# Set-up hand-over into the block loop: which queues issue the third token tile's load and the first gates broadcast, and where the tensor engine runs the first expert chunk

A Trainium2 kernel in raw Bass, reviewed for correctness before it was run.

## The reference

~~~python
import numpy as np
import jax
import jax.numpy as jnp
def _softmax(x, axis=-1):
    return jax.nn.softmax(x, axis=axis)
def _gelu(x):
    return jax.nn.gelu(x, approximate=True)
def _silu(x):
    return jax.nn.silu(x)
def _sigmoid(x):
    return jax.nn.sigmoid(x)
def _layernorm(x, axis=-1, eps=1e-05):
    m = jnp.mean(x, axis=axis, keepdims=True)
    v = jnp.var(x, axis=axis, keepdims=True)
    return (x - m) / jnp.sqrt(v + eps)
def _scatter_add(tgt, idx, src, axis=0):
    return tgt.at[idx].add(src)
def _segment_sum(src, seg, n):
    return jax.ops.segment_sum(src, seg, n)
kernel_name = 'mk_cond_resid_d4_seqx_r4_186389'
def setup_inputs(seed: int=0):
    np.random.seed(seed)
    _w = jnp.asarray
    def _rec_inputs():
        import jax
        import jax.numpy as jnp
        _rk = jax.random.key(seed)
        x = -0.0002928 + 1 * jax.random.normal(jax.random.fold_in(_rk, 1), (8, 512, 256), jnp.float32)
        _lenS = 512 - jax.random.randint(jax.random.fold_in(_rk, 7), (8,), 0, max(1, 512 // 4) + 1, jnp.int32)
        _lenS2 = 512 - jax.random.randint(jax.random.fold_in(_rk, 8), (8,), 0, max(1, 512 // 4) + 1, jnp.int32)
        cond_1024 = 0.000887014 + 1.03683 * jax.random.normal(jax.random.fold_in(_rk, 11), (8, 256), jnp.float32)
        return (x, cond_1024)
    x, cond_1024 = _rec_inputs()
    def _L0_cond_setup():
        import jax, jax.numpy as jnp
        import numpy as np
        TOP_K = 2
        N_EXPERTS = 8
        N_SHARED = 1
        EPS = 1e-09
        key = jax.random.key(seed)
        ks = jax.random.split(key, 10)
        B, T, d = (2, 512, 256)
        h_s, h_r, E = (512, 128, N_EXPERTS)
        return {'x': jax.random.normal(ks[0], (B, T, d), jnp.float32), 't_emb': jax.random.normal(ks[1], (B, d), jnp.float32), 'router_w': jax.random.normal(ks[2], (E, d), jnp.float32) * 0.01, 'router_t_w': jax.random.normal(ks[3], (E, d), jnp.float32) * 0.01, 'router_bias': jnp.zeros((E,), jnp.float32), 'sw1': jax.random.normal(ks[4], (h_s, d), jnp.float32) * 0.02, 'sw3': jax.random.normal(ks[5], (h_s, d), jnp.float32) * 0.02, 'sw2': jax.random.normal(ks[6], (d, h_s), jnp.float32) * 0.02, 'rw1': jax.random.normal(ks[7], (E, h_r, d), jnp.float32) * 0.02, 'rw2': jax.random.normal(ks[8], (E, d, h_r), jnp.float32) * 0.02}
    _L0_cond_all = _L0_cond_setup()
    _L0_cond_in = {k: v for k, v in _L0_cond_all.items() if k in ('router_w', 'router_t_w', 'router_bias', 'sw1', 'sw3', 'sw2', 'rw1', 'rw2')}
    del _L0_cond_all
    def _L1_cond_setup():
        import jax, jax.numpy as jnp
        import numpy as np
        INV_SQRT2 = 0.7071067811865476
        key = jax.random.key(seed)
        k1, k2, k3, k4 = jax.random.split(key, 4)
        B, N, d = (8, 1024, 256)
        scale = 1.0 / np.sqrt(d)
        return {'v': jax.random.normal(k1, (B, N, d), dtype=jnp.float32), 'q_pool': jax.random.normal(k2, (B, d), dtype=jnp.float32), 'W1': jax.random.normal(k3, (d, d), dtype=jnp.float32) * scale, 'b1': jnp.zeros((d,), dtype=jnp.float32), 'W2': jax.random.normal(k4, (d, d), dtype=jnp.float32) * scale, 'b2': jnp.zeros((d,), dtype=jnp.float32)}
    _L1_cond_all = _L1_cond_setup()
    _L1_cond_in = {k: v for k, v in _L1_cond_all.items() if k in ('W1', 'b1', 'W2', 'b2')}
    del _L1_cond_all
    def _L2_cond_setup():
        import jax, jax.numpy as jnp
        import numpy as np
        RANK = 8
        LN_EPS = 1e-05
        key = jax.random.key(seed)
        ks = jax.random.split(key, 8)
        B, T, D = (16, 256, 256)
        A = 256
        I = 256
        OUT = D * RANK * 4
        s = 0.02
        return {'x': jax.random.normal(ks[0], (B, T, D), jnp.float32), 'ada_emb': jax.random.normal(ks[1], (B, A), jnp.float32), 'base_up': jax.random.normal(ks[2], (D, D), jnp.float32) * s, 'base_down': jax.random.normal(ks[3], (D, D), jnp.float32) * s, 'ln_gamma': jnp.ones((A,), jnp.float32), 'ln_beta': jnp.zeros((A,), jnp.float32), 'W1': jax.random.normal(ks[4], (A, I), jnp.float32) / np.sqrt(A), 'bias1': jnp.zeros((I,), jnp.float32), 'W2': jax.random.normal(ks[5], (I, OUT), jnp.float32) / np.sqrt(I), 'bias2': jnp.zeros((OUT,), jnp.float32)}
    _L2_cond_all = _L2_cond_setup()
    _L2_cond_in = {k: v for k, v in _L2_cond_all.items() if k in ('base_up', 'base_down', 'ln_gamma', 'ln_beta', 'W1', 'bias1', 'W2', 'bias2')}
    del _L2_cond_all
    def _L3_cond_setup():
        import jax, jax.numpy as jnp
        import numpy as np
        B, T, C = (64, 128, 256)
        key = jax.random.key(seed)
        ks = jax.random.split(key, 17)
        s_in = 1.0 / np.sqrt(C)
        def lin(kw, kb, fan_in):
            s = 1.0 / np.sqrt(fan_in)
            W = jax.random.uniform(kw, (C, fan_in), jnp.float32, -s, s)
            b = jax.random.uniform(kb, (C,), jnp.float32, -s, s)
            return (W, b)
        Wxz, bxz = lin(ks[0], ks[1], C)
        Whz, bhz = lin(ks[2], ks[3], C)
        Wxr, bxr = lin(ks[4], ks[5], C)
        Whr, bhr = lin(ks[6], ks[7], C)
        Wxh, bxh = lin(ks[8], ks[9], C)
        Whh, bhh = lin(ks[10], ks[11], C)
        Whq, bhq = lin(ks[12], ks[13], C)
        X = jax.random.normal(ks[14], (B, T, C), jnp.float32)
        h0 = jax.random.normal(ks[15], (B, C), jnp.float32)
        return {'X': X, 'h0': h0, 'Wxz': Wxz, 'bxz': bxz, 'Whz': Whz, 'bhz': bhz, 'Wxr': Wxr, 'bxr': bxr, 'Whr': Whr, 'bhr': bhr, 'Wxh': Wxh, 'bxh': bxh, 'Whh': Whh, 'bhh': bhh, 'Whq': Whq, 'bhq': bhq}
    _L3_cond_all = _L3_cond_setup()
    _L3_cond_in = {k: v for k, v in _L3_cond_all.items() if k in ('Wxz', 'bxz', 'Whz', 'bhz', 'Wxr', 'bxr', 'Whr', 'bhr', 'Wxh', 'bxh', 'Whh', 'bhh', 'Whq', 'bhq')}
    del _L3_cond_all
    return {'x': x, 'cond_1024': cond_1024, 'L0_cond_router_w': _L0_cond_in['router_w'], 'L0_cond_router_t_w': _L0_cond_in['router_t_w'], 'L0_cond_router_bias': _L0_cond_in['router_bias'], 'L0_cond_sw1': _L0_cond_in['sw1'], 'L0_cond_sw3': _L0_cond_in['sw3'], 'L0_cond_sw2': _L0_cond_in['sw2'], 'L0_cond_rw1': _L0_cond_in['rw1'], 'L0_cond_rw2': _L0_cond_in['rw2'], 'L1_cond_W1': _L1_cond_in['W1'], 'L1_cond_b1': _L1_cond_in['b1'], 'L1_cond_W2': _L1_cond_in['W2'], 'L1_cond_b2': _L1_cond_in['b2'], 'L2_cond_base_up': _L2_cond_in['base_up'], 'L2_cond_base_down': _L2_cond_in['base_down'], 'L2_cond_ln_gamma': _L2_cond_in['ln_gamma'], 'L2_cond_ln_beta': _L2_cond_in['ln_beta'], 'L2_cond_W1': _L2_cond_in['W1'], 'L2_cond_bias1': _L2_cond_in['bias1'], 'L2_cond_W2': _L2_cond_in['W2'], 'L2_cond_bias2': _L2_cond_in['bias2'], 'L3_cond_Wxz': _L3_cond_in['Wxz'], 'L3_cond_bxz': _L3_cond_in['bxz'], 'L3_cond_Whz': _L3_cond_in['Whz'], 'L3_cond_bhz': _L3_cond_in['bhz'], 'L3_cond_Wxr': _L3_cond_in['Wxr'], 'L3_cond_bxr': _L3_cond_in['bxr'], 'L3_cond_Whr': _L3_cond_in['Whr'], 'L3_cond_bhr': _L3_cond_in['bhr'], 'L3_cond_Wxh': _L3_cond_in['Wxh'], 'L3_cond_bxh': _L3_cond_in['bxh'], 'L3_cond_Whh': _L3_cond_in['Whh'], 'L3_cond_bhh': _L3_cond_in['bhh'], 'L3_cond_Whq': _L3_cond_in['Whq'], 'L3_cond_bhq': _L3_cond_in['bhq']}
def reference(x, cond_1024, L0_cond_router_w, L0_cond_router_t_w, L0_cond_router_bias, L0_cond_sw1, L0_cond_sw3, L0_cond_sw2, L0_cond_rw1, L0_cond_rw2, L1_cond_W1, L1_cond_b1, L1_cond_W2, L1_cond_b2, L2_cond_base_up, L2_cond_base_down, L2_cond_ln_gamma, L2_cond_ln_beta, L2_cond_W1, L2_cond_bias1, L2_cond_W2, L2_cond_bias2, L3_cond_Wxz, L3_cond_bxz, L3_cond_Whz, L3_cond_bhz, L3_cond_Wxr, L3_cond_bxr, L3_cond_Whr, L3_cond_bhr, L3_cond_Wxh, L3_cond_bxh, L3_cond_Whh, L3_cond_bhh, L3_cond_Whq, L3_cond_bhq):
    import jax
    import jax.numpy as jnp
    def _L0_cond_ref(x, t_emb, router_w, router_t_w, router_bias, sw1, sw3, sw2, rw1, rw2):
        import jax, jax.numpy as jnp
        import numpy as np
        TOP_K = 2
        N_EXPERTS = 8
        N_SHARED = 1
        EPS = 1e-09
        B, T, C = x.shape
        N = B * T
        x_flat = x.reshape(N, C)
        shared_out = jnp.einsum('nh,dh->nd', jax.nn.silu(x_flat @ sw1.T) * (x_flat @ sw3.T), sw2)
        t_bias = t_emb @ router_t_w.T
        t_bias_flat = jnp.broadcast_to(t_bias[:, None, :], (B, T, N_EXPERTS)).reshape(N, N_EXPERTS)
        s = jax.nn.sigmoid((x_flat @ router_w.T + t_bias_flat).astype(jnp.float32))
        sel_scores = s + router_bias
        _, topk_idx = jax.lax.top_k(sel_scores, TOP_K)
        s_sel = jnp.take_along_axis(s, topk_idx, axis=1)
        denom = jnp.sum(s_sel, axis=1, keepdims=True)
        gates = jnp.where(denom > EPS, s_sel / (denom + EPS), 1.0 / TOP_K).astype(x.dtype)
        combine = jnp.sum(gates[:, :, None] * jax.nn.one_hot(topk_idx, N_EXPERTS, dtype=x.dtype), axis=1)
        H = jax.nn.gelu(jnp.einsum('nd,ehd->enh', x_flat, rw1), approximate=False)
        O = jnp.einsum('enh,edh->end', H, rw2)
        routed_out = jnp.einsum('end,ne->nd', O, combine)
        out = (shared_out + routed_out) / (N_SHARED + TOP_K)
        return out.reshape(B, T, C)
    def _L1_cond_ref(v, q_pool, W1, b1, W2, b2):
        import jax, jax.numpy as jnp
        import numpy as np
        INV_SQRT2 = 0.7071067811865476
        B, N, d = v.shape
        h = jax.nn.silu(q_pool @ W1.T + b1)
        gate = jax.nn.sigmoid(h @ W2.T + b2)[:, None, :]
        levels = int(np.log2(N))
        a = v
        details = []
        for _ in range(levels):
            e, o = (a[:, 0::2], a[:, 1::2])
            details.append((e - o) * INV_SQRT2)
            a = (e + o) * INV_SQRT2
        a = a * gate
        for dc in reversed(details):
            dc = dc * gate
            e = (a + dc) * INV_SQRT2
            o = (a - dc) * INV_SQRT2
            n = e.shape[1]
            a = jnp.stack([e, o], axis=2).reshape(B, 2 * n, d)
        return v + a
    def _L2_cond_ref(x, ada_emb, base_up, base_down, ln_gamma, ln_beta, W1, bias1, W2, bias2):
        import jax, jax.numpy as jnp
        import numpy as np
        RANK = 8
        LN_EPS = 1e-05
        B, T, D = x.shape
        R = RANK
        mu = jnp.mean(ada_emb, axis=-1, keepdims=True)
        var = jnp.mean(jnp.square(ada_emb - mu), axis=-1, keepdims=True)
        c = (ada_emb - mu) / jnp.sqrt(var + LN_EPS) * ln_gamma + ln_beta
        h = jax.nn.gelu(c @ W1 + bias1, approximate=False)
        w = h @ W2 + bias2
        a1, b1, a2, b2 = [t.reshape(B, D, R) for t in jnp.split(w, 4, axis=-1)]
        u = jnp.einsum('btd,bdr->btr', x, a2)
        mid = jnp.einsum('btd,dl->btl', x, base_down) + jnp.einsum('btr,blr->btl', u, b2)
        mid = jax.nn.gelu(mid, approximate=False)
        v = jnp.einsum('blr,btl->btr', b1, mid)
        out = jnp.einsum('btl,kl->btk', mid, base_up) + jnp.einsum('bkr,btr->btk', a1, v)
        return x + out
    def _L3_cond_ref(X, h0, Wxz, bxz, Whz, bhz, Wxr, bxr, Whr, bhr, Wxh, bxh, Whh, bhh, Whq, bhq):
        import jax, jax.numpy as jnp
        import numpy as np
        B, T, C = (64, 128, 256)
        Xz = jnp.einsum('btc,hc->tbh', X, Wxz) + bxz
        Xr = jnp.einsum('btc,hc->tbh', X, Wxr) + bxr
        Xh = jnp.einsum('btc,hc->tbh', X, Wxh) + bxh
        def step(H, xs):
            xz, xr, xh = xs
            Z = jax.nn.sigmoid(xz + H @ Whz.T + bhz)
            R = jax.nn.sigmoid(xr + H @ Whr.T + bhr)
            H_tilda = jnp.tanh(xh + R * H @ Whh.T + bhh)
            H_new = Z * H + (1.0 - Z) * H_tilda
            Y = H_new @ Whq.T + bhq
            return (H_new, Y)
        _, Ys = jax.lax.scan(step, h0, (Xz, Xr, Xh))
        return jnp.transpose(Ys, (1, 0, 2))
    x = x + _L0_cond_ref(x, cond_1024, L0_cond_router_w, L0_cond_router_t_w, L0_cond_router_bias, L0_cond_sw1, L0_cond_sw3, L0_cond_sw2, L0_cond_rw1, L0_cond_rw2)
    x = x + _L1_cond_ref(x, cond_1024, L1_cond_W1, L1_cond_b1, L1_cond_W2, L1_cond_b2)
    x = x + _L2_cond_ref(x, cond_1024, L2_cond_base_up, L2_cond_base_down, L2_cond_ln_gamma, L2_cond_ln_beta, L2_cond_W1, L2_cond_bias1, L2_cond_W2, L2_cond_bias2)
    x = x + _L3_cond_ref(x, cond_1024, L3_cond_Wxz, L3_cond_bxz, L3_cond_Whz, L3_cond_bhz, L3_cond_Wxr, L3_cond_bxr, L3_cond_Whr, L3_cond_bhr, L3_cond_Wxh, L3_cond_bxh, L3_cond_Whh, L3_cond_bhh, L3_cond_Whq, L3_cond_bhq)
    return x
_drawn_inputs = setup_inputs
def setup_inputs(seed=0):
    import zlib
    import numpy as np
    out = dict(_drawn_inputs(seed))
    spreads = {'L0_cond_router_bias': (0.0, 0.768),
     'L1_cond_b1': (0.0, 0.8),
     'L1_cond_b2': (0.0, 0.8),
     'L2_cond_ln_gamma': (1.0, 0.2),
     'L2_cond_ln_beta': (0.0, 0.1),
     'L2_cond_bias1': (0.0, 0.1),
     'L2_cond_bias2': (0.0, 0.1)}
    factors = {'L0_cond_router_w': 8.0,
     'L0_cond_router_t_w': 8.0,
     'L0_cond_sw1': 7.049,
     'L0_cond_sw3': 6.947,
     'L0_cond_sw2': 6.848,
     'L0_cond_rw1': 6.133,
     'L0_cond_rw2': 6.005,
     'L2_cond_base_up': 3.933,
     'L2_cond_base_down': 3.835,
     'L3_cond_Wxz': 200.0,
     'L3_cond_bxz': 200.0,
     'L3_cond_Whz': 200.0,
     'L3_cond_bhz': 200.0,
     'L3_cond_Wxr': 200.0,
     'L3_cond_bxr': 64.0,
     'L3_cond_Whr': 64.0,
     'L3_cond_bhr': 64.0,
     'L3_cond_Wxh': 200.0,
     'L3_cond_bxh': 200.0,
     'L3_cond_Whh': 200.0,
     'L3_cond_bhh': 200.0,
     'L3_cond_Whq': 200.0,
     'L3_cond_bhq': 200.0}
    for name, (base, spread) in spreads.items():
        noise = np.random.default_rng([zlib.crc32(name.encode()), seed]).standard_normal(out[name].shape)
        drawn = base * np.exp(spread * noise) if base else spread * noise
        out[name] = jnp.asarray(drawn.astype(out[name].dtype))
    for name, factor in factors.items():
        out[name] = (out[name] * factor).astype(out[name].dtype)
    return out
~~~

## The kernel before

This version passed the check below.

Parts that the change does not touch are left out, as marked.

~~~python
from contextlib import ExitStack
import numpy as np
import concourse.bass as bass
from concourse import mybir
ALU = mybir.AluOpType
ACT = mybir.ActivationFunctionType
F32 = mybir.dt.float32
BF16 = mybir.dt.bfloat16
F16 = mybir.dt.float16
U32 = mybir.dt.uint32
AX_X = mybir.AxisListType.X
AX_XY = mybir.AxisListType.XY
P = 128
B, T, D = 8, 512, 256
KC = D // P
TOK = P
STEPS = TOK // B
BLOCKS = T // STEPS
HS = 512
EXPERTS, HR = 8, 128
RANK = 8
BR = B * RANK
ADAPT = 4 * RANK * D
HPARTS = 2
W_TOP, S_TOP = 14, 12
X_TOP, F_TOP = 14, 14
PARTS = ((0, 0), (0, 1), (1, 0))
SW1, SW3, RW1 = 0, HS, 2 * HS
X_RUN = 4 * KC * len(PARTS)
Y_RUN = KC * KC * len(PARTS)
TURN = 7
WARM = 7
WARM_CN, WARM_SHARED, WARM_GATED = 1, 4, 4
GATE_OPS = 13
QUADS = P // 32
EARLY = 12 * B
Z, R, H = range(3)
PAIRS = ((2, 1), (3, 0))
SPAN = 32
EPS_GATE, EPS_LN = 1e-9, 1e-5
LEAST_PEAK = 2.0 ** -40
EXPONENT_BITS = 0x7F800000
# ... lines 43 to 52 left out
def build(nc, a, out, gates_dram):
    with ExitStack() as ctx:
        def sb(name, shape, dt=F32):
            return ctx.enter_context(nc.sbuf_tensor(name, shape, dt))
        def ps(name, shape=(P, 512), dt=F32):
            return ctx.enter_context(nc.psum_tensor(name, list(shape), dt))
        def sem(name):
            return ctx.enter_context(nc.semaphore(name))
        sw1 = sb("sw1", [P, KC, HS])
        sw3 = sb("sw3", [P, KC, HS])
        sw2 = sb("sw2", [P, HS // P, D])
        rw1 = sb("rw1", [P, KC, EXPERTS * HR])
        rw2 = sb("rw2", [P, EXPERTS, D])
        rw = sb("rw", [P, KC, EXPERTS])
        rtw = sb("rtw", [P, KC, EXPERTS])
        rbias = sb("rbias", [P, EXPERTS])
        l1w1 = sb("l1w1", [P, KC, D])
        l1w2 = sb("l1w2", [P, KC, D])
# ... lines 71 to 85 left out
        ident = sb("ident", [P, P])
        iota = sb("iota", [P, EXPERTS])
        own = sb("own", [P, 2, TOK])
        cond_tok = sb("cond_tok", [P, KC, TOK])
        condT = cond_tok[:, :, 0:B]
        cond = sb("cond", [B, D])
        tbias = sb("tbias", [P, EXPERTS])
        l1pre = sb("l1pre", [P, KC, B])
        l1sig = sb("l1sig", [P, KC, B])
# ... lines 95 to 103 left out
        a2b1 = sb("a2b1", [P, KC, P])
        xt = sb("xt", [P, 2, KC, TOK])
        xahead = sb("xahead", [P, KC, TOK])
        holder = sb("holder", [P, 1])
        score = sb("score", [P, EXPERTS])
        euler = sb("euler", [P, EXPERTS])
        expn = sb("expn", [P, EXPERTS])
        exp1 = sb("exp1", [P, EXPERTS])
        sg = sb("sg", [P, EXPERTS])
        sel = sb("sel", [P, EXPERTS])
        top8 = sb("top8", [P, 8])
        idx = sb("idx", [P, 8], U32)
        idxf = sb("idxf", [P, 2])
        first = sb("first", [P, EXPERTS])
        chosen = sb("chosen", [P, EXPERTS])
        ssel = sb("ssel", [P, EXPERTS])
        den = sb("den", [P, 4])
        scaled = sb("scaled", [P, EXPERTS])
        comb = sb("comb", [P, 32])
        sig1 = sb("sig1", [P, HS])
# ... lines 124 to 126 left out
        ge = sb("ge", [P, 2, 4 * TOK])
        gates = sb("gates", [P, QUADS, EXPERTS, 32])
        comb_rows = sb("comb_rows", [P, 32])
        x1 = sb("x1", [P, KC, TOK])
        x2 = sb("x2", [P, KC, TOK])
# ... lines 132 to 150 left out
        inv = sb("inv", [P, 5])
        upw = sb("upw", [P, 2, KC, 2 * HS + EXPERTS * HR], F16)
        x16 = sb("x16", [P, 2, 2, KC, TOK], F16)
        upeaks = sb("upeaks", [P, 4])
# ... lines 155 to 194 left out
        y_ps = E47[:, 0:KC * TOK].rearrange("p (k t) -> p k t", k=KC)
        score_ps = (E47[:, KC * TOK:KC * TOK + EXPERTS], gate_z[0][:, 0:EXPERTS])
        l0_ps = E5[:, 0:KC * TOK].rearrange("p (k t) -> p k t", k=KC)
        mid_ps = E5[:, 0:KC * TOK].rearrange("p (k t) -> p k t", k=KC)
# ... lines 199 to 204 left out
        bq_in, ident_in, l1w2_in, abias_in, bias_in, wq_in, wx_scaled, setup_pool, peaks_dve, peaks_pe, scales_done = (
            sem(n) for n in ("bq_in", "ident_in", "l1w2_in", "abias_in", "bias_in", "wq_in", "wx_scaled", "setup_pool", "peaks_dve", "peaks_pe", "scales_done"))
        x_in = [sem("x_in0"), sem("x_in1")]
        wxz_in, wxh_in = sem("wxz_in"), sem("wxh_in")
        stored = sem("stored")
# ... lines 210 to 216 left out
        spread_done = sem("spread_done")
        rows_ready = sem("rows_ready")
        w_scaled = sem("w_scaled")
        bits_set = sem("bits_set")
        comb_out = sem("comb_out")
        l0w3_in, l0o_in, own_in = (sem(n) for n in ("l0w3_in", "l0o_in", "own_in"))
        gates_in = sem("gates_in")
        biases = sem("biases")
        seeded = sem("seeded")
# ... lines 226 to 236 left out
        names = ("scores_done", "a1_done", "a3_done", "ex47_done", "ex03_done", "l0_done",
                 "u_done", "mid_done", "v_done", "l2_done", "y_done",
                 "score_exp", "a1_sig", "score_in", "gating", "sa_done", "gs_done", "pe47_done", "ge47_done", "pe03_done", "ge03_done",
                 "x1_done", "x2_done", "um_done", "g2_done", "vm_done", "x3_done", "out_done")
        (scores_done, a1_done, a3_done, ex47_done, ex03_done, l0_done,
         u_done, mid_done, v_done, l2_done, y_done,
         score_exp, a1_sig, score_in, gating, sa_done, gs_done, pe47_done, ge47_done, pe03_done, ge03_done,
         x1_done, x2_done, um_done, g2_done, vm_done, x3_done, out_done) = (sem(n) for n in names)
        (r_done, z_done, h_done, rg_done, zg_done, ht_done, rh_hi, rh_all, rh_low, zsum_done, zh_done,
         st_hi, st_all, st_low) = (
# ... lines 247 to 254 left out
            return (0, b), b % 2, at, b > 0, 0 <= b < BLOCKS - 1, b < BLOCKS - 2, b < BLOCKS - 3
        def later(m, d):
            return (m[0], m[1] + d)
        @block.sync
        def _(sp):
            def load_x(m, par):
                at = token_start(m)
                sp.dma_start(xt[:, par], a["xT"][:, :, at:at + TOK]).then_inc(x_in[par], 16)
            def load_aw2(i):
                columns = slice(i * RANK * D, (i + 1) * RANK * D)
                sp.dma_start(aw2[:, :, columns], a["aw2"][:, :, columns]).then_inc(ad2_in[i], 16)
            sp.dma_start(cond_tok[:], a["cond_tok"]).then_inc(cond_in, 16)
            sp.dma_start(cond[:], a["cond"]).then_inc(cond_in, 16)
            load_x((0, 0), 0)
            sp.dma_start(sw1[:], a["sw1"]).then_inc(l0w_in, 16)
            sp.dma_start(sw3[:], a["sw3"]).then_inc(l0w3_in, 16)
            sp.dma_start(rw1[:], a["rw1"]).then_inc(l0r_in, 16)
            sp.dma_start(l1w1[:], a["l1w1"]).then_inc(l1_in, 16)
            sp.dma_start(sw2[:], a["sw2"]).then_inc(l0o_in, 16)
            sp.dma_start(l1w2[:], a["l1w2"]).then_inc(l1w2_in, 16)
            sp.dma_start(rw2[:], a["rw2"]).then_inc(l0o_in, 16)
            sp.dma_start(aw1[:], a["aw1"]).then_inc(ad_in, 16)
            for g in range(3):
                sp.dma_start(wh[:, g], a["wh"][g]).then_inc(rec_in, 16)
            load_aw2(2)
            load_aw2(1)
            sp.dma_start(down[:], a["down"]).then_inc(l2_in, 16)
            load_aw2(3)
            load_aw2(0)
            sp.dma_start(up[:], a["up"]).then_inc(up_in, 16)
            sp.dma_start(wx[:, R], a["wx"][R]).then_inc(wxr_in, 16)
            sp.dma_start(wx[:, Z], a["wx"][Z]).then_inc(wxz_in, 16)
            sp.dma_start(wx[:, H], a["wx"][H]).then_inc(wxh_in, 16)
            sp.dma_start(wq[:], a["wq"]).then_inc(wq_in, 16)
            def store(m):
                at = token_start(m)
                sp.wait_ge(out_done, count(m, 1))
                sp.dma_start(out[:, :, at:at + TOK], osb[:]).then_inc(stored, 16)
            def spread_gates(r):
                sp.wait_ge(rows_ready, r)
                sp.wait_ge(gates_in, 16 * (r - 1))
                sp.dma_start(gates_dram, comb_rows[:]).then_inc(comb_out, 16)
                sp.wait_ge(comb_out, 16 * r)
                sp.wait_ge(ge47_done, r)
                sp.wait_ge(ge03_done, r)
                sp.dma_start(gates[:], gates_dram.rearrange("(q e) j -> q e j", q=QUADS)[:, 0:EXPERTS]
                             .partition_broadcast(P)).then_inc(gates_in, 16)
            def body(m, par, has_y, has_l23, has_l0, has_router):
                if m[1] == 0:
                    spread_gates(2)
                if has_router:
                    sp.wait_ge(x1_done, count(later(m, 1), KC))
                    load_x(later(m, 3), 1 - par)
                if has_y:
                    store(later(m, -1))
                if has_router:
                    spread_gates(m[1] + 3)
            blocks(body)
            at = token_start((0, BLOCKS - 1))
            sp.wait_ge(out_done, BLOCKS)
            sp.dma_start(out[:, :, at:at + EARLY], osb[:, :, 0:EARLY]).then_inc(stored, 16)
            sp.wait_ge(out_done, BLOCKS + 1)
            sp.dma_start(out[:, :, at + EARLY:at + TOK], osb[:, :, EARLY:TOK]).then_inc(stored, 16)
            sp.wait_ge(stored, 16 * (BLOCKS + 1))
        @block.gpsimd
        def _(pool):
            pool.dma_start(ident[:], a["ident"]).then_inc(ident_in, 16)
            pool.dma_start(l1b[:], a["l1b"]).then_inc(l1b_in, 16)
            pool.wait_ge(setup_dve, 3)
            pool.tensor_tensor(lnv[:, 2:3], lnv[:, 0:1], lnv[:, 1:2], ALU.pow).then_inc(setup_pool, 1)
            pool.memset(ah[:], 0.0).then_inc(zeroed, 1)
            def exp_scores(m):
                pool.wait_ge(score_in, count(m, 1))
                pool.tensor_tensor(expn[:], euler[:], score[:], ALU.pow).then_inc(score_exp, 1)
            def fit_sum(m):
                pool.wait_ge(xsum_done, fitted(m))
                pool.tensor_scalar(xsum16[:], xsum[:], LEAST_PEAK, None, ALU.max).then_inc(xsum16_done, 1)
            def fit_back(m, par):
                pool.wait_ge(xpow_done, fitted(m))
                pool.tensor_scalar(undo[:, par, 1:2], xpow[:], fback[:], None, ALU.mult).then_inc(undo_done, 1)
                pool.wait_ge(undo_done, fitted(m, 3) - 2)
                pool.tensor_scalar(undo[:, par, 0:1], undo[:, par, 1:2], 0.5, None, ALU.mult).then_inc(undo_done, 1)
                pool.tensor_tensor(undo[:, par, 2:3], undo[:, par, 1:2], undo[:, par, 1:2], ALU.mult).then_inc(undo_done, 1)
            pool.memset(euler[:], float(np.e)).then_inc(setup_pool, 1)
            pool.wait_ge(setup_pool, 2)
            exp_scores((0, 0))
            pool.wait_ge(gating, 1)
            exp_scores((0, 1))
# ... lines 343 to 358 left out
        def _(pe):
# ... lines 360 to 367 left out
            def scores(m, par, slot=0):
                pe.wait_ge(x_in[par], pair_count(m, 16))
                for k in range(KC):
                    i = mm(score_ps[slot], xt[:, par, k], rw[:, k], k == 0, k == KC - 1)
                return i
            def up_chunks(ps_, w, par, chunks, done, last):
                for c in chunks:
                    for k in range(KC):
                        i = mm(ps_[:, c % 4 * TOK:(c % 4 + 1) * TOK], w[:, k, c * P:(c + 1) * P], xt[:, par, k],
                               k == 0, k == KC - 1)
                if last:
# ... lines 379 to 457 left out
                at = slice(lo * B, hi * B)
                for n, (wpart, spart) in enumerate(((0, 0), (1, 0), (0, 1))):
                    if spart == 1:
                        pe.wait_ge(st_low, STEPS * (BLOCKS - 1) + hi + 1)
                    for half in range(KC):
                        for k in range(KC):
                            i = mm(y_ps[:, half, at].rearrange("p (s b) -> p s b", b=B),
                                   wqp[:, wpart, k, half * P:(half + 1) * P], state[:, 1, lo:hi, k, :, 1 - spart],
                                   n == 0 and half == 0 and k == 0, n == 2 and k == KC - 1)
                i.then_inc(y_done, 1)
            def load_first(g, wpart):
                pe.ldweights(whp[:, wpart, g, 0, 0:P])
            def recur(p_, g, wpart, view, part, last=None, loaded=False):
                for half in range(KC):
                    for k in range(KC):
                        put = mm_loaded if loaded and half == 0 and k == 0 else mm
                        i = put(p_[:, half], whp[:, wpart, g, k, half * P:(half + 1) * P], view[:, k, part], False,
                               last is not None)
                if last is not None:
                    i.then_inc(last, 1)
            def update_gate(par, now, old):
                for wpart in range(HPARTS):
                    for half in range(KC):
                        for k in range(KC):
                            i = mm(z_ps[par][:, :, half, now].rearrange("p a c -> p c a"), whp[:, wpart, Z, k, half * P:(half + 1) * P],
                                   old[:, k], False, wpart == HPARTS - 1)
                return i
            def first_reset_gate():
                pr = rh_ps[0][:, 0, :, 0:B]
                parts = state[:, 1, STEPS - 1].rearrange("p k b a -> p k a b")
                pe.wait_ge(st_hi, 1)
                pe.wait_ge(st_low, 1)
                pe.wait_ge(split_w, 1)
                pe.wait_ge(seeded, 1)
                recur(pr, R, 0, parts, 1)
                recur(pr, R, 1, parts, 1)
                recur(pr, R, 0, parts, 0)
            def first_step():
                experts_03_chunk((0, 1), 1, 0)
                pe.wait_ge(x3_done, 1)
                pe.wait_ge(wx_scaled, 1)
                project_part(0, 0, 4).then_inc(r_done, 1)
                pe.wait_ge(wx_scaled, 2)
                pe.wait_ge(seeded, 2)
                project_part(0, 4, 8)
                update_gate(0, slice(0, B), state[:, 1, STEPS - 1]).then_inc(z_done, 1)
                pe.wait_ge(wx_scaled, 3)
                pe.wait_ge(rg_done, 1)
                project_part(0, 8, 12)
            def step(m, par, s):
                n = step_count(m, s)
                if n == 1:
                    first_step()
                    return
                now = slice(s * B, (s + 1) * B)
                pr = rh_ps[par][:, 0, :, now]
                bp, bs = before(par, s)
                old = state[:, bp, bs]
                parts = old.rearrange("p k b a -> p k a b")
                load_first(R, 0)
                pe.wait_ge(st_hi, n)
                recur(pr, R, 0, parts, 1, loaded=True)
                recur(pr, R, 1, parts, 1)
                load_first(R, 0)
                pe.wait_ge(st_low, n)
                recur(pr, R, 0, parts, 0, r_done, loaded=True)
                update_gate(par, now, old).then_inc(z_done, 1)
            def step_end(m, par, s):
                n = step_count(m, s)
                ph = rh_ps[par][:, 1, :, s * B:(s + 1) * B]
                load_first(H, 0)
                pe.wait_ge(rh_hi, n)
                recur(ph, H, 0, rhp, 0, loaded=True)
                recur(ph, H, 1, rhp, 0)
                load_first(H, 0)
                pe.wait_ge(rh_low, n)
                recur(ph, H, 0, rhp, 1, h_done, loaded=True)
            def set_bits(t):
                return mm(t[:, :], zeros[:, 0:P], zeros[:], True, True)
            def keep_busy(times):
                for n in range(times):
                    mm(A1[:, :], zeros[:, 0:P], zeros[:], True, True)
            def experts_03_chunk(m, par, c):
                if c == 0:
                    pe.wait_ge(sa_done, count(m, 1))
                    pe.wait_ge(xpow_done, 1)
                up_chunks(A1, rw1, par, range(c, c + 1), ex03_done, c == 3)
            def between_z_h(m, par, s, has_y, has_l23, has_l0, has_router):
# ... lines 546 to 549 left out
                if has_l0:
                    if m[1] < 0 and s == 10:
                        experts_03_chunk(m2, par, 2)
                    if m[1] >= 0:
                        for at, lo, hi in ((1, 11, 20), (9, 52, 61), (10, 75, 84)):
# ... lines 555 to 565 left out
                    if s == 14:
                        l0_out(1, "r", (6, 7))
                        pe.wait_ge(ge03_done, count(m2, 1))
                    if s == 15:
                        l0_out(0, "r", (3,))
# ... lines 571 to 590 left out
            def between_steps(m, par, s, has_y, has_l23, has_l0, has_router):
# ... lines 592 to 595 left out
                if has_l0:
                    if m[1] < 0 and s in (9, 10):
                        experts_03_chunk(m2, par, 2 * (s - 9) + 1)
                    if m[1] >= 0:
                        for at, lo, hi in ((0, 0, 11), (1, 20, 24), (2, 24, 28), (3, 28, 42), (4, 42, 46), (5, 46, 48),
# ... lines 601 to 606 left out
                    if s == 12:
                        l0_out(1, "s", (3,))
                        pe.wait_ge(ge47_done, count(m2, 1))
                        l0_out(0, "r", (4, 5))
                    if s == 13:
# ... lines 612 to 674 left out
            def out_47(m):
                pe.wait_ge(ge47_done, count(m, 1))
                l0_out(0, "r", (4, 5, 6, 7))
                l0_out(1, "r", (4, 5, 6, 7))
            def out_03(m):
                pe.wait_ge(ge03_done, count(m, 1))
                l0_out(0, "r", (0, 1, 2, 3))
                l0_out(1, "r", (0, 1, 2, 3), done=l0_done)
            def adapt(p, part):
                slot = PAIRS[p][part]
                pe.wait_ge(ad2_in[slot], 16)
                for r in range(2):
                    shift = SPAN - B - (2 * part + r) * B
                    for k in range(KC):
                        for t in range(QUADS):
                            at = (slot * RANK + 2 * t + r) * D
                            i = mm(pair_ps[p][t * SPAN:(t + 1) * SPAN], ah[:, k, shift:shift + SPAN],
# ... lines 692 to 701 left out
            for k in range(KC):
                i = mm(A1[:, 0:EXPERTS], cond_tok[:, k], rtw[:, k], k == 0, k == KC - 1)
            i.then_inc(setup_pe, 1)
            scores(m0, 0).then_inc(scores_done, 1)
# ... lines 706 to 740 left out
            i.then_inc(setup_pe, 1)
            out_47(m0)
            pe.wait_ge(ahead_in, 16)
            for k in range(KC):
                i = mm(score_ps[0], xahead[:, k], rw[:, k], k == 0, k == KC - 1)
            i.then_inc(scores_done, 1)
            out_03(m0)
            set_bits(gate_rh[1])
            set_bits(gate_z[1]).then_inc(bits_set, 1)
            pe.wait_ge(setup_dve, 8)
            pe.wait_ge(peaks_dve, 6)
            mm(gate_rh[0][0:5, 0:P], peak[:], ident[:], True, True).then_inc(peaks_pe, 1)
            shared_up(m1, 1)
            pe.wait_ge(peaks_dve, 8)
            mm(gate_rh[0][:, P:P + 5], ones4[:], peakd[:], True, True).then_inc(peaks_pe, 1)
            pe.wait_ge(zeroed, 1)
            pe.wait_ge(setup_act, 3)
            adapt(0, 0)
            adapt(0, 1)
            gated_up(m1, 1)
            pe.wait_ge(low_dve, 1)
            for k in range(KC):
                i = mm(gate_rh[0][:, k * P:(k + 1) * P], low[:, 0, k * P:(k + 1) * P], ident[:], True, True)
            i.then_inc(lowT_pe, 1)
            pe.wait_ge(l2_in, 16)
            mid_base(m0)
            pe.wait_ge(score_in, 3)
            up_chunks(E47, rw1, 1, range(4, 5), ex47_done, False)
            pe.wait_ge(ready_dve, 4)
            low_in_rank(x2).then_inc(u_done, 1)
            set_bits(gate_rh[0]).then_inc(bits_set, 1)
            up_chunks(E47, rw1, 1, range(5, 6), ex47_done, False)
            pe.wait_ge(sa_done, 2)
            sum_x((0, 2), 1)
            adapt(1, 0)
            up_chunks(E47, rw1, 1, range(6, 8), ex47_done, True)
            pe.wait_ge(low_dve, 2)
            mid_low(m0)
            pe.wait_ge(g2_done, 1)
            pe.wait_ge(gs_done, 2)
            for k in range(KC):
                i = mm(A3[:, 0:TOK], a2b1[:, k], g2[:, k], k == 0, k == KC - 1)
            i.then_inc(v_done, 1)
            adapt(1, 1)
            pe.wait_ge(up_in, 16)
            up_base(m0, start=True)
            pe.wait_ge(vm_done, 1)
            pe.wait_ge(low_dve, 3)
            up_low(m0)
            set_bits(gate_z[0]).then_inc(bits_set, 1)
            first_reset_gate()
            pe.wait_ge(x_in[0], 32)
            blocks(body)
            pe.wait_ge(ysb_done, BLOCKS)
            pe.wait_ge(st_hi, STEPS * BLOCKS + 1)
            last_y(EARLY // B, STEPS)
        @block.scalar
        def _(act):
            def func(o, i, f, **kw):
                return act.activation(o, i, f, **kw)
            def tanh_a1(m, scale=0.5):
                act.wait_ge(a1_done, count(m, 1))
                func(sig1[:], A1[:, :], ACT.Tanh, scale=scale).then_inc(a1_sig, 1)
            def gelu_experts(m, group, p_, ready, done, scale=1.0):
                act.wait_ge(ready, count(m, 1))
                func(pe_e[:, group], p_[:, :], ACT.Gelu, scale=scale).then_inc(done, 1)
            def sum_sizes(m, x):
                func(spent[:], x, ACT.Abs, accum_out=xsum[:]).then_inc(xsum_done, 1)
            def split_x(m, par):
                act.wait_ge(xfit_done, fitted(m))
                func(x16[:, par, 0], xt[:, par], ACT.Copy, scale=xfit[:]).then_inc(xhi_done, 1)
            def out_rows(m, hi=TOK):
                act.wait_ge(y_done, count(m, 1))
                for half in range(KC):
                    i = func(ysb[:, half, 0:hi], y_ps[:, half, 0:hi], ACT.Identity, scale=yscale[:],
                             bias=bq[:, half:half + 1])
                i.then_inc(ysb_done, 1)
            def last_x3():
                act.wait_ge(x3_done, BLOCKS)
                for half in range(KC):
                    i = func(x3b[:, half], x3[:, 1, half, EARLY:TOK], ACT.Identity, bias=bq[:, half:half + 1])
                i.then_inc(x3b_done, 1)
            def gelu_mid(m):
                act.wait_ge(mid_done, count(m, 1))
                func(g2[:], mid_ps, ACT.Gelu).then_inc(g2_done, 1)
            def after(m, par, s, has_y, has_l23, has_l0, has_router):
                m1, m2 = later(m, 1), later(m, 2)
                q = 1 - par
                if has_y and s == 1:
                    out_rows(later(m, -1))
# ... lines 831 to 859 left out
                if has_router and s == 5:
                    act.wait_ge(x_in[q], pair_count(later(m, 3), 16))
                    sum_sizes(later(m, 3), xt[:, q])
                if has_router and s == 9:
                    split_x(later(m, 3), q)
# ... lines 865 to 880 left out
                    func(rg[:], rh_ps[par][:, 0, :, now], ACT.Tanh, scale=tanh_scale[R]).then_inc(rg_done, 1)
                    bp, bs = before(par, s)
                    act.wait_ge(st_all, n)
                    func(halves[:, bp, :, bs * B:(bs + 1) * B], hist[:, bp, bs, :, :, 1], ACT.Copy, scale=0.5).then_inc(half_done, 1)
                    act.wait_ge(zsum_done, n)
                    func(zg[:], zsum[:], ACT.Tanh, scale=tanh_scale[Z]).then_inc(zg_done, 1)
                    act.wait_ge(h_done, n)
                    func(hin[:, :, :, 0], rh_ps[par][:, 1, :, now], ACT.Tanh, scale=tanh_scale[H]).then_inc(ht_done, 1)
                    after(*filling(m, s))
            act.dma_start(rtw[:], a["rtw"]).then_inc(l0_in, 16)
            act.dma_start(rw[:], a["rw"]).then_inc(l0_in, 16)
            act.dma_start(rbias[:], a["rbias"].partition_broadcast(P)).then_inc(const_in, 16)
            act.dma_start(iota[:], a["iota"]).then_inc(const_in, 16)
            act.dma_start(xt[:, 1], a["xT"][:, :, TOK:2 * TOK]).then_inc(x_in[1], 16)
            act.dma_start(lnab[:], a["lnab"]).then_inc(lnab_in, 16)
            act.dma_start(bx[:], a["bx"]).then_inc(bias_in, 16)
            act.dma_start(bh[:], a["bh"]).then_inc(bias_in, 16)
            act.dma_start(bq[:], a["bq"]).then_inc(bq_in, 16)
            act.dma_start(own[:], a["own"]).then_inc(own_in, 16)
            act.dma_start(xahead[:], a["xT"][:, :, 2 * TOK:3 * TOK]).then_inc(ahead_in, 16)
            act.dma_start(abias[:], a["abias"]).then_inc(abias_in, 16)
            m0, m1 = (0, 0), (0, 1)
            tanh_a1(m0)
            act.wait_ge(setup_dve, 6)
            func(l1sig[:], l1pre[:], ACT.Tanh, scale=0.5).then_inc(setup_act, 1)
            gelu_experts(m0, 1, E47, ex47_done, pe47_done)
            gelu_experts(m0, 0, A1, ex03_done, pe03_done)
            act.wait_ge(rows_ready, 1)
            act.dma_start(gates_dram, comb_rows[:]).then_inc(comb_out, 16)
            act.wait_ge(setup_dve, 8)
            func(l1sig[:], l1pre[:], ACT.Tanh, scale=0.5).then_inc(setup_act, 1)
            act.wait_ge(lnab_in, 16)
            act.wait_ge(setup_pe, 5)
            act.wait_ge(zeroed, 1)
            for half in range(KC):
                i = func(ah[:, half, SPAN - B:SPAN], gate_z[0][:, half * B:(half + 1) * B], ACT.Gelu,
                         bias=lnab[:, 2, half:half + 1])
            i.then_inc(setup_act, 1)
            act.wait_ge(x1_done, KC)
            act.dma_start(xt[:, 0], a["xT"][:, :, 2 * TOK:3 * TOK]).then_inc(x_in[0], 16)
            tanh_a1(m1)
            act.wait_ge(scales_done, 1)
            for g in range(3):
                func(wrest[:, g], wh[:, g], ACT.Copy, scale=wscale[:, g:g + 1]).then_inc(w_scaled, 1)
            act.wait_ge(comb_out, 16)
            act.dma_start(gates[:], gates_dram.rearrange("(q e) j -> q e j", q=QUADS)[:, 0:EXPERTS]
                          .partition_broadcast(P)).then_inc(gates_in, 16)
            for g in range(3):
                func(whp[:, 0, g], wh[:, g], ACT.Copy, scale=wscale[:, g:g + 1]).then_inc(w_scaled, 1)
            act.wait_ge(scales_done, 2)
            func(upw[:, 0, :, SW1:SW1 + HS], sw1[:], ACT.Copy, scale=fscale[:]).then_inc(upw_hi, 1)
            func(upw[:, 0, :, SW3:SW3 + HS], sw3[:], ACT.Copy, scale=fscale[:]).then_inc(upw_hi, 1)
            act.wait_ge(ahead_in, 16)
            sum_sizes((0, 2), xahead[:])
            for k in range(KC):
                func(upw[:, 0, k, RW1:], rw1[:, k], ACT.Copy, scale=fscale[:]).then_inc(upw_hi, 1)
            for g in (Z, R, H):
                act.reg_load(tanh_scale[g], unscale[0:1, g:g + 1].bitcast(U32))
            gelu_mid(m0)
            gelu_experts(m1, 1, E47, ex47_done, pe47_done)
            act.wait_ge(biases, 3)
            act.wait_ge(bits_set, 2)
            seed_rh(0)
            act.wait_ge(wxr_in, 16)
            func(wx[:, R], wx[:, R], ACT.Copy, scale=xscale[:, R:R + 1]).then_inc(wx_scaled, 1)
            act.wait_ge(wxz_in, 16)
            func(wx[:, Z], wx[:, Z], ACT.Copy, scale=xscale[:, Z:Z + 1]).then_inc(wx_scaled, 1)
            act.wait_ge(wxh_in, 16)
            func(wx[:, H], wx[:, H], ACT.Copy, scale=xscale[:, H:H + 1]).then_inc(wx_scaled, 1)
            act.wait_ge(bq_in, 16)
            act.wait_ge(bits_set, 3)
            seed_z(0)
            blocks(body)
        @block.vector
        def _(dve):
            def add_router_bias(m, slot=0):
                dve.wait_ge(scores_done, count(m, 1))
                dve.scalar_tensor_tensor(score[:], score_ps[slot], -1.0, tbias[:], ALU.mult, ALU.subtract)\
                   .then_inc(score_in, 1)
            def gate_op(m, k):
                if k == 0:
                    dve.wait_ge(score_exp, count(m, 1))
                    i = dve.tensor_scalar(exp1[:], expn[:], 1.0, None, ALU.add)
                else:
                    dve.wait_ge(gating, count(m, GATE_OPS, k - GATE_OPS))
# ... lines 966 to 992 left out
                if k == 12:
                    if m[1] == 1:
                        dve.wait_ge(spread_done, 2)
                    i = dve.scalar_tensor_tensor(comb[:, 0:EXPERTS], chosen[:], den[:, 3:4], scaled[:], ALU.mult, ALU.add)
                i.then_inc(gating, 1)
            def comb_to_rows(m):
                dve.wait_ge(gating, count(m, GATE_OPS))
                if m[1] > 1:
                    dve.wait_ge(comb_out, 16 * (m[1] - 1))
                dve.transpose(comb_rows[:], comb[:]).then_inc(rows_ready, 1)
            def fit_q():
                dve.wait_ge(qtot_done, 1)
# ... lines 1005 to 1041 left out
            def times_gate_part(m, group, part, mine, done):
                columns = slice(part * 2 * TOK, (part + 1) * 2 * TOK)
                at = 4 * group + 2 * part
                if part == 0:
                    dve.wait_ge(mine, count(m, 1))
                    dve.wait_ge(gates_in, 16 * m[1])
                i = dve.tensor_tensor(ge[:, group, columns].rearrange("p (e q j) -> p e q j", e=2, q=QUADS),
                                      pe_e[:, group, columns].rearrange("p (e q j) -> p e q j", e=2, q=QUADS),
                                      gates[:, :, at:at + 2].rearrange("p q e j -> p e q j"), ALU.mult)
                if part == 1:
                    i.then_inc(done, 1)
# ... lines 1053 to 1059 left out
            def rest_x(m, par, k):
                dve.wait_ge(xhi_done, fitted(m))
                i = dve.scalar_tensor_tensor(x16[:, par, 1, k], xt[:, par, k], xfit[:], x16[:, par, 0, k],
                                             ALU.mult, ALU.subtract)
                if k == KC - 1:
# ... lines 1065 to 1069 left out
            def finish_l0(m, par):
                dve.wait_ge(l0_done, count(m, 1))
                for k in range(KC):
                    dve.scalar_tensor_tensor(x1[:, k], l0_ps[:, k], 1.0 / 6.0, xt[:, par, k], ALU.mult, ALU.add)\
                       .then_inc(x1_done, 1)
            def l1(m, k):
                dve.wait_ge(x1_done, count(m, KC, k + 1 - KC))
                g = gate2[:, k].unsqueeze(1).to_broadcast([P, STEPS, B])
                dve.tensor_tensor(x2[:, k].rearrange("p (t b) -> p t b", b=B),
# ... lines 1079 to 1090 left out
            def early(m, par, s, has_y, has_l23, has_l0, has_router):
# ... lines 1092 to 1116 left out
                if has_l0 and s in (11, 12):
                    times_gate_part(m2, 1, s - 11, pe47_done, ge47_done)
                if has_l0 and s in (13, 14):
                    times_gate_part(m2, 0, s - 13, pe03_done, ge03_done)
                if has_router:
                    if m[1] >= 0:
# ... lines 1123 to 1194 left out
            dve.wait_ge(setup_pe, 1)
            link(dve.tensor_copy(tbias[:], A1[:, 0:EXPERTS]))
            add_router_bias(m0)
            def gates_whole(m):
# ... lines 1199 to 1222 left out
            dve.memset(seed[:, 3], 0.0).then_inc(biases, 1)
            times_spread(m0, 1, pe47_done, ge47_done)
            dve.wait_ge(l0w_in, 16)
            dve.tensor_reduce(upeaks[:, 0:1], sw1[:], AX_XY, ALU.max, apply_absolute_value=True)
            times_spread(m0, 0, pe03_done, ge03_done)
            dve.wait_ge(setup_pe, 4)
            dve.wait_ge(ready_dve, 3)
# ... lines 1230 to 1317 left out
def kernel(**inputs):
# ... lines 1319 to 1330 left out
    arrays = {
        "xT": rows(f["x"].transpose(2, 1, 0).reshape(D, T * B)),
        "cond_tok": rows(f["cond_1024"].T[:, tok % B]),
        "cond": f["cond_1024"],
        "sw1": rows(f[L0 + "sw1"].T), "sw3": rows(f[L0 + "sw3"].T), "sw2": rows(f[L0 + "sw2"].T),
        "rw1": rows(f[L0 + "rw1"].reshape(EXPERTS * HR, D).T),
        "rw2": rows(f[L0 + "rw2"].transpose(0, 2, 1).reshape(EXPERTS * HR, D)),
        "rw": rows(f[L0 + "router_w"].T), "rtw": rows(f[L0 + "router_t_w"].T), "rbias": f[L0 + "router_bias"],
        "l1w1": rows(f[L1 + "W1"].T), "l1w2": rows(f[L1 + "W2"].T),
# ... lines 1340 to 1342 left out
        "lnab": np.stack([vec(f[L2 + n]) for n in ("ln_gamma", "ln_beta", "bias1")], 1),
        "abias": np.stack([np.stack([np.repeat(f[L2 + "bias2"].reshape(4, D, RANK)[i].T.reshape(QUADS, 2, D), B, 1) for i in p], 1)
                           .reshape(P, D) for p in PAIRS], 1),
        "wx": np.stack([rows(f[L3 + "Wx" + g].T) for g in g3]),
# ... lines 1347 to 1352 left out
        "iota": np.tile(np.arange(EXPERTS, dtype=np.float32), (P, 1)),
# ... lines 1354 to 1358 left out
    for name, v in arrays.items():
        v = np.ascontiguousarray(v)
        feeds[f"in_{name}"] = v
        handles[name] = nc.dram_tensor(f"in_{name}", v.shape, mybir.dt.from_np(v.dtype), kind="ExternalInput").ap()
    out = nc.dram_tensor("out_0", (P, KC, T * B), F32, kind="ExternalOutput").ap()
    gates_dram = nc.dram_tensor("gates_t", (P, 32), F32).ap()
    build(nc, handles, out, gates_dram)
    r = _run(nc, [feeds], core_ids=[0])
    got = r.results[0]["out_0"]
    return np.ascontiguousarray(got.reshape(P, KC, T, B).transpose(3, 2, 1, 0).reshape(B, T, D))
~~~

## The change

The change takes two DMA issues, the reload of `xt[:, 0]` and the first broadcast into `gates`, off the busy scalar engine and puts them on the sync queue, behind the weight loads. It also moves expert chunk 0 of block 1 from `first_step` into set-up, into the gap where the tensor engine waits for the mid-layer gelu. The tensor engine's wait on the reload before the block loop is dropped, since that engine does not read the tile there. The aim is a shorter path to the first recurrent step with unchanged arithmetic.

~~~diff
--- before.py
+++ after.py
@@ -289,19 +289,24 @@
             def store(m):
                 at = token_start(m)
                 sp.wait_ge(out_done, count(m, 1))
                 sp.dma_start(out[:, :, at:at + TOK], osb[:]).then_inc(stored, 16)
+            sp.wait_ge(x1_done, KC)
+            load_x((0, 2), 0)
             def spread_gates(r):
-                sp.wait_ge(rows_ready, r)
-                sp.wait_ge(gates_in, 16 * (r - 1))
-                sp.dma_start(gates_dram, comb_rows[:]).then_inc(comb_out, 16)
+                if r > 1:
+                    sp.wait_ge(rows_ready, r)
+                    sp.wait_ge(gates_in, 16 * (r - 1))
+                    sp.dma_start(gates_dram, comb_rows[:]).then_inc(comb_out, 16)
                 sp.wait_ge(comb_out, 16 * r)
-                sp.wait_ge(ge47_done, r)
-                sp.wait_ge(ge03_done, r)
+                if r > 1:
+                    sp.wait_ge(ge47_done, r)
+                    sp.wait_ge(ge03_done, r)
                 sp.dma_start(gates[:], gates_dram.rearrange("(q e) j -> q e j", q=QUADS)[:, 0:EXPERTS]
                              .partition_broadcast(P)).then_inc(gates_in, 16)
             def body(m, par, has_y, has_l23, has_l0, has_router):
                 if m[1] == 0:
+                    spread_gates(1)
                     spread_gates(2)
                 if has_router:
                     sp.wait_ge(x1_done, count(later(m, 1), KC))
                     load_x(later(m, 3), 1 - par)
@@ -492,9 +497,8 @@
                 recur(pr, R, 0, parts, 1)
                 recur(pr, R, 1, parts, 1)
                 recur(pr, R, 0, parts, 0)
             def first_step():
-                experts_03_chunk((0, 1), 1, 0)
                 pe.wait_ge(x3_done, 1)
                 pe.wait_ge(wx_scaled, 1)
                 project_part(0, 0, 4).then_inc(r_done, 1)
                 pe.wait_ge(wx_scaled, 2)
@@ -775,8 +779,9 @@
             adapt(1, 0)
             up_chunks(E47, rw1, 1, range(6, 8), ex47_done, True)
             pe.wait_ge(low_dve, 2)
             mid_low(m0)
+            experts_03_chunk(m1, 1, 0)
             pe.wait_ge(g2_done, 1)
             pe.wait_ge(gs_done, 2)
             for k in range(KC):
                 i = mm(A3[:, 0:TOK], a2b1[:, k], g2[:, k], k == 0, k == KC - 1)
@@ -788,9 +793,8 @@
             pe.wait_ge(low_dve, 3)
             up_low(m0)
             set_bits(gate_z[0]).then_inc(bits_set, 1)
             first_reset_gate()
-            pe.wait_ge(x_in[0], 32)
             blocks(body)
             pe.wait_ge(ysb_done, BLOCKS)
             pe.wait_ge(st_hi, STEPS * BLOCKS + 1)
             last_y(EARLY // B, STEPS)
@@ -915,17 +919,12 @@
             for half in range(KC):
                 i = func(ah[:, half, SPAN - B:SPAN], gate_z[0][:, half * B:(half + 1) * B], ACT.Gelu,
                          bias=lnab[:, 2, half:half + 1])
             i.then_inc(setup_act, 1)
-            act.wait_ge(x1_done, KC)
-            act.dma_start(xt[:, 0], a["xT"][:, :, 2 * TOK:3 * TOK]).then_inc(x_in[0], 16)
             tanh_a1(m1)
             act.wait_ge(scales_done, 1)
             for g in range(3):
                 func(wrest[:, g], wh[:, g], ACT.Copy, scale=wscale[:, g:g + 1]).then_inc(w_scaled, 1)
-            act.wait_ge(comb_out, 16)
-            act.dma_start(gates[:], gates_dram.rearrange("(q e) j -> q e j", q=QUADS)[:, 0:EXPERTS]
-                          .partition_broadcast(P)).then_inc(gates_in, 16)
             for g in range(3):
                 func(whp[:, 0, g], wh[:, g], ACT.Copy, scale=wscale[:, g:g + 1]).then_inc(w_scaled, 1)
             act.wait_ge(scales_done, 2)
             func(upw[:, 0, :, SW1:SW1 + HS], sw1[:], ACT.Copy, scale=fscale[:]).then_inc(upw_hi, 1)
~~~

## The check

The check is the build for the chip, then a run in the instruction-level simulator with its race detector on. The run must end, and the outputs must be finite and agree with the reference within bounds. The ways it can end:

A. it passes
B. a data race: two accesses to the same memory (SBUF, PSUM or DRAM) that nothing orders, a PSUM bank conflict among them
C. a semaphore race: a wait that different increments can meet, or an increment or clear that is not ordered with a wait and can change what the wait sees
D. deadlock or hang: instructions wait on each other for ever, whether the build finds the cycle, the simulator stops, or the run times out
E. NaN or inf turns up in an output or on the way
F. wrong values: finite, but they differ from the reference by more than the check allows
G. a read of memory that was never written or still holds another tile's data, or an access out of bounds
H. the build refuses the kernel: no space, an operand or instruction that the hardware rules do not allow, or a check of the builder such as low-precision accumulation
I. the chip stops the program with an error

## The review, before the run

**`xt[:, 0]`, tile (0, 2): least trusted.**
- The writer is now `load_x((0, 2), 0)` on SP, which raises `x_in[0]` from 16 to 32.
- The write side is guarded. `sp.wait_ge(x1_done, KC)` puts it after `finish_l0(m0)`, and through `l0_done` after the tensor engine's reads of the old tile.
- The read side needs a wait for 32. With `TURN = 7`, the first seven steps carry the filler of block -1 at s = 9..15, where `par` is 1 and `q` is 0.
- In that filler ACT runs `if has_router and s == 9: split_x(later(m, 3), q)`. This is `func(x16[:, par, 0], xt[:, par], ACT.Copy, scale=xfit[:])` on `xt[:, 0]`, right after step 1.
- `split_x` waits only on `xfit_done`. For this tile the scale comes from `sum_sizes((0, 2), xahead[:])`, so it depends on `ahead_in` and not on `x_in[0]`.
- The usual guard, `act.wait_ge(x_in[q], ...)` at s == 5, is skipped because this filler starts at s = 9.
- Before, the chain was `pe.wait_ge(x_in[0], 32)`, then `h_done` = 1, then `act.wait_ge(h_done, n)`, then `split_x`. Removing the PE wait cuts it.
- PE `scores` does not help, because tile (0, 2) is scored from `xahead`. No other visible wait asks `x_in[0]` for 32; the next is 48, for tile (0, 4).
- DVE `rest_x` waits on `xhi_done` and inherits the gap. `finish_l0` for (0, 2) also reads the tile; it waits on `l0_done`, not on `x_in[0]`.
- Later traffic on the same queue gives this read no cover. The Trainium skill's "DMA: Bandwidth & Descriptors" says only the full completion count proves that data landed. `gates_in` belongs to another transfer and is first needed at s = 11, after the read.
- The load now also queues behind every weight load, `wq` included, so it may land later than it did from ACT.
- The same missing wait leaves no wait for 32 before the increment towards 48 is issued; the next waits ask for the total of 48.

**`gates`, first broadcast.** `spread_gates(1)` waits `comb_out` ≥ 16, raised by ACT's store of `comb_rows`, so `gates_dram` is written before it is read. DVE waits `gates_in` ≥ 16 for (0, 1). `spread_gates(2)` waits `gates_in` ≥ 16 before it overwrites `gates_dram`, and `ge47_done`, `ge03_done` ≥ 2 before it overwrites `gates`. Skipping the `ge` waits for r = 1 is covered by the earlier `x1_done` wait. Safe.

**SP order.** The new `x1_done` wait follows the issue of all weights, and x1 of block 0 needs nothing that SP issues later. No cycle.

**ACT without `x1_done`.** `tanh_a1(m1)` still waits `a1_done` = 2, as in the loop. `pe_e` is reused only after `ex47_done` = 2. PE issues that work after `out_47(m0)` has waited on `ge47_done`. Safe.

**Chunk 0 in A1.** It waits `sa_done` ≥ 2 and `xpow_done` ≥ 1, so earlier readers of A1 are finished. Later chunks use other columns; their start flag clears written-bits but not data, as the skill's PSUM page states, and chunk 0 is already complete. `xt[:, 1]` and `rw1` were already read by the E47 chunks.

Neither `adapt(1, 1)` nor `up_base` appears to use A1. The late `set_bits(gate_z[0])` suggests `pair_ps` sits in that bank. The old order would already have overwritten an L2 result in A1 before `x3_done`.

**Deadlock.** PE now needs `xpow_done` before it issues `v_done`. If DVE computed `xpow` only after waiting on `v_done`, the two would block each other. That DVE stretch is left out. `sum_x((0, 2), 1)` precedes `mid_low` and ACT's `sum_sizes` precedes `gelu_mid`, so its inputs are ready early.

**Numerics and build.** Operands, shapes and dtypes are unchanged. If the DMA did land late, stale tile-0 values would be finite. A happens-before race check should object first.

Chances: A 10%, B 76%, C 3%, D 6%, E 1%, F 2%, G 1%, H 0.5%, I 0.5%.

Forecast: B

## The result

The version failed with a data race.

~~~text
RaceCondition: Single-core race (core 0)
READ(xt) without proper synchronization with prior op WRITE(xt) that updates x_in0 to 32, but this READ only waited on x_in0 >= 16. The prior op is SDMA packets on HWDGE queue of SP (qSPDynamicHW) engines 0,1,2,3,4,5,6,7,8,9,10,11,12,13,14,15 (#24 on engine 0).
Prior Instruction I-77 :  SP DMACopy wait:S[x1_done]>=2 out=[dt.float32@xt_set:[[512, 128], [128, 2], [1, 128]]] in=[dt.float32@in_xT_set+256:[[4096, 256], [1, 1], [1, 128]]] queue=qSPDynamicHW mode=Copy oob_is_err=True cce_op=AluOpType.bypass single_packet=False ant_dge_precooked=False  update:S[x_in0]+=16
Current Instruction I-27110 : ACT Activation wait:S[xfit_done]>=1 out=[dt.float16@x16_set:[[1024, 128], [1, 256]]] in=[dt.float32@xt_set:[[512, 128], [1, 256]], 0, dt.float32@xfit_set:[[1, 128], [1, 1]], 0] func=ActivationFunctionType.Copy  update:S[xhi_done]++1
~~~

## The repair

A later version passed the same check. Against the failing version:

~~~diff
--- before.py
+++ after.py
@@ -805,18 +805,19 @@
             def tanh_a1(m, scale=0.5):
                 act.wait_ge(a1_done, count(m, 1))
                 func(sig1[:], A1[:, :], ACT.Tanh, scale=scale).then_inc(a1_sig, 1)
             def gelu_experts(m, group, p_, ready, done, scale=1.0):
                 act.wait_ge(ready, count(m, 1))
                 func(pe_e[:, group], p_[:, :], ACT.Gelu, scale=scale).then_inc(done, 1)
             def sum_sizes(m, x):
                 func(spent[:], x, ACT.Abs, accum_out=xsum[:]).then_inc(xsum_done, 1)
             def split_x(m, par):
+                act.wait_ge(x_in[par], pair_count(m, 16))
                 act.wait_ge(xfit_done, fitted(m))
                 func(x16[:, par, 0], xt[:, par], ACT.Copy, scale=xfit[:]).then_inc(xhi_done, 1)
             def out_rows(m, hi=TOK):
                 act.wait_ge(y_done, count(m, 1))
                 for half in range(KC):
                     i = func(ysb[:, half, 0:hi], y_ps[:, half, 0:hi], ACT.Identity, scale=yscale[:],
                              bias=bq[:, half:half + 1])
                 i.then_inc(ysb_done, 1)
             def last_x3():
~~~

## Why

**The fault.** The change removes `pe.wait_ge(x_in[0], 32)`. It was the only visible wait for the reload of `xt[:, 0]` with token tile (0, 2), and no wait takes its place.

The writer in the message is the new SP line `load_x((0, 2), 0)`. Its source is `in_xT_set+256`, which is 2 × `TOK`. It carries `wait:S[x1_done]>=2`, which matches `sp.wait_ge(x1_done, KC)`, and it takes `x_in0` from 16 to 32. In SP's printed program 24 transfers come before it, ending with `wq`. That fits "#24 on engine 0" when counted from zero.

The reader is the ACT copy in `split_x`: `func(x16[:, par, 0], xt[:, par], ACT.Copy, scale=xfit[:])`. Both operands in the message have offset zero, so `par` is 0. The wait `S[xfit_done]>=1` marks the first fitted tile, which is (0, 2).

**Why the reader had no cover.**
- `xfit_done` comes from `sum_sizes((0, 2), xahead[:])`. The scale is computed from a separate copy of the same tokens, guarded by `ahead_in`, and says nothing about `xt[:, 0]`.
- In later blocks ACT meets `act.wait_ge(x_in[q], pair_count(later(m, 3), 16))` at s == 5, ahead of `split_x` at s == 9. The first filler starts after s == 5, so tile (0, 2) misses that wait. `filling` is left out, but `TURN = 7` and `act.wait_ge(xfit_done, fitted(m))` at 1 agree with this.
- The tensor engine scores tile (0, 2) from `xahead`, so it passes on no wait for 32.

What remains is an inherited 16, from the first tile, as in "this READ only waited on x_in0 >= 16".

**Why the earlier version passed.** The tensor engine waited for 32 before `blocks(body)`. ACT then waited on `h_done`, which that engine raises inside the loop, and only afterwards ran `split_x`. The wait ordered a read that another engine makes.

**The repair.** One line is added to `split_x`: `act.wait_ge(x_in[par], pair_count(m, 16))`. For (0, 2) the count must be 32, the second 16 on that semaphore; `pair_count` is left out, so this is inferred.

The line is a cure and does not merely silence the check. ACT now waits for the full completion count of the transfer it reads. DVE's `rest_x` inherits the order through `xhi_done`. In later blocks the line repeats the s == 5 wait and should find it met. It also lets the tensor engine start the loop without stalling on the load.

The moved `gates` broadcast, the moved `experts_03_chunk(m1, 1, 0)` and SP's new order remain unchanged in the version that passes. None of them had to change for the check to pass, and the passing run closes the deadlock and PSUM doubts raised about them.

**Not settled.** No run shows whether the output would have been wrong. The message names one unordered read; whether others, such as `finish_l0` on tile (0, 2), would also have been reported is not shown. Restoring the tensor engine's wait instead would probably pass too (not run).

## On a chip

It could do harm: if the load were late, `split_x` would split old tile-0 data, in whole or in part, and give wrong values for tile (0, 2). The Trainium skill's "DMA: Bandwidth & Descriptors" says that only the full completion count shows the data has landed, and ACT did not wait for it before this read. Nothing shown tells how often it would be late; ACT's waits on the `wx` loads, issued ahead of it on the same queue, may make lateness less likely but do not order this read.

## The review in hindsight

The review was right, and it named the buffer, both instructions and the missing count. The deciding step was to treat the removed tensor-engine wait as a link in a chain: "`pe.wait_ge(x_in[0], 32)`, then `h_done` = 1, then `act.wait_ge(h_done, n)`, then `split_x`". It did not accept that a wait is idle because the engine holding it does not read the tile.

It then closed the other ways to 32 one by one. The s == 5 guard is skipped by the first filler, the scale comes from `xahead`, scoring uses `xahead`, and queue order is not completion.

Its doubts about `xpow_done` and about chunk 0 in A1 proved empty, since both lines remain in the version that passes. It had given them small weight, and the DVE lines that would settle the first are left out.

## What to carry to other kernels

Before removing a semaphore wait, list every engine that is ordered through it, not only the engine that executes it. When a loop starts part-way through its schedule, check whether the first trip skips a guard that later trips run, and count the value its readers have really waited for. Put the wait for a DMA's full count at the read that needs it. A semaphore for a second copy of the same data, or a transfer's place in a queue, is no substitute.
